# A change to a kernel

A Trainium2 kernel in Tile for eight cores. Each change is traced through the code before it is run; then its result is given, and at the end why.

## The reference

~~~python
import numpy as np
import jax
import jax.numpy as jnp
def _softmax(x, axis=-1):
    return jax.nn.softmax(x, axis=axis)
def _gelu(x):
    return jax.nn.gelu(x, approximate=True)
def _silu(x):
    return jax.nn.silu(x)
def _sigmoid(x):
    return jax.nn.sigmoid(x)
def _layernorm(x, axis=-1, eps=1e-05):
    m = jnp.mean(x, axis=axis, keepdims=True)
    v = jnp.var(x, axis=axis, keepdims=True)
    return (x - m) / jnp.sqrt(v + eps)
def _scatter_add(tgt, idx, src, axis=0):
    return tgt.at[idx].add(src)
def _segment_sum(src, seg, n):
    return jax.ops.segment_sum(src, seg, n)
kernel_name = 'mk_xattn_ffn_d1_seqx_r2_4f4bd9'
def setup_float32(seed: int=0):
    np.random.seed(seed)
    _w = jnp.asarray
    def _rec_inputs():
        import jax
        import jax.numpy as jnp
        _rk = jax.random.key(0)
        x = -0.000125 + 0.9999 * jax.random.normal(jax.random.fold_in(_rk, 1), (8, 512, 2048), jnp.float32)
        _lenS = 512 - jax.random.randint(jax.random.fold_in(_rk, 7), (8,), 0, max(1, 512 // 4) + 1, jnp.int32)
        _lenS2 = 512 - jax.random.randint(jax.random.fold_in(_rk, 8), (8,), 0, max(1, 512 // 4) + 1, jnp.int32)
        _ctx_4096P = jax.random.normal(jax.random.fold_in(_rk, 11), (8, 16, 2048), jnp.float32)
        _ctx_4096c = jax.random.dirichlet(jax.random.fold_in(_rk, 511), 0.3 * jnp.ones((16,), jnp.float32), (8, 512))
        _ctx_4096t = jnp.einsum('bsk,bkd->bsd', _ctx_4096c, _ctx_4096P)
        _ctx_4096t = _ctx_4096t * jax.lax.rsqrt(jnp.mean(jnp.square(_ctx_4096t)) + 1e-12) * 0.953939
        ctx_4096 = -1.52775e-05 + 0.999936 * (_ctx_4096t + 0.3 * jax.random.normal(jax.random.fold_in(_rk, 611), (8, 512, 2048), jnp.float32))
        return (x, ctx_4096)
    x, ctx_4096 = _rec_inputs()
    def _L0_xattn_setup():
        import jax, jax.numpy as jnp
        import numpy as np
        H = 8
        C = 2
        def _autocorrelation(Q, K, V):
            B, L, D = Q.shape
            d = D // H
            q = Q.reshape(B, L, H, d).transpose(0, 2, 1, 3)
            k = K.reshape(B, L, H, d).transpose(0, 2, 1, 3)
            v = V.reshape(B, L, H, d).transpose(0, 2, 1, 3)
            qf = jnp.fft.fft(q, axis=2)
            kf = jnp.fft.fft(k, axis=2)
            corr = jnp.fft.ifft(qf * jnp.conj(kf), axis=2).real
            topk = int(C * np.log(L))
            w, idx = jax.lax.top_k(corr.transpose(0, 1, 3, 2), topk)
            w = jax.nn.softmax(w, axis=-1)
            pos = jnp.arange(L)[:, None]
            out = jnp.zeros_like(v)
            for i in range(topk):
                g = jnp.minimum(idx[:, :, None, :, i] + pos, L - 1)
                out = out + w[:, :, None, :, i] * jnp.take_along_axis(v, g, axis=2)
            return out.transpose(0, 2, 1, 3).reshape(B, L, D)
        key = jax.random.key(0)
        k1, k2, k3 = jax.random.split(key, 3)
        B, L, D = (16, 256, 2048)
        Q = jax.random.normal(k1, (B, L, D), dtype=jnp.float32)
        K = jax.random.normal(k2, (B, L, D), dtype=jnp.float32)
        V = jax.random.normal(k3, (B, L, D), dtype=jnp.float32)
        return {'Q': Q, 'K': K, 'V': V}
    _L0_xattn_all = _L0_xattn_setup()
    _L0_xattn_in = {k: v for k, v in _L0_xattn_all.items() if k in ()}
    del _L0_xattn_all
    def _L0_ffn_setup():
        import jax, jax.numpy as jnp
        import numpy as np
        IN_F = 2048
        OUT_F = 2048
        RANK = 8
        NUM_EXPERTS = 64
        TOP_K = 16
        ROUTER_DIM = 16
        ALPHA = 32
        SCALING = ALPHA / TOP_K
        BOTTLENECK = NUM_EXPERTS * RANK
        key = jax.random.key(0)
        ks = jax.random.split(key, 5)
        x = jax.random.normal(ks[0], (4, 2048, IN_F), dtype=jnp.float32)
        bound_a = float(np.sqrt(6.0 / IN_F))
        A_w = jax.random.uniform(ks[1], (BOTTLENECK, IN_F), jnp.float32, -bound_a, bound_a)
        B_w = jax.random.normal(ks[2], (OUT_F, BOTTLENECK), dtype=jnp.float32) * 0.02
        Wq_w = jax.random.normal(ks[3], (ROUTER_DIM, IN_F), dtype=jnp.float32) * 0.02
        keys = jax.random.normal(ks[4], (NUM_EXPERTS, ROUTER_DIM), dtype=jnp.float32) * 0.01
        return {'x': x, 'A_w': A_w, 'B_w': B_w, 'Wq_w': Wq_w, 'keys': keys}
    _L0_ffn_all = _L0_ffn_setup()
    _L0_ffn_in = {k: v for k, v in _L0_ffn_all.items() if k in ('A_w', 'B_w', 'Wq_w', 'keys')}
    del _L0_ffn_all
    return {'x': x, 'ctx_4096': ctx_4096, 'L0_ffn_A_w': _L0_ffn_in['A_w'], 'L0_ffn_B_w': _L0_ffn_in['B_w'], 'L0_ffn_Wq_w': _L0_ffn_in['Wq_w'], 'L0_ffn_keys': _L0_ffn_in['keys']}
def reference_float32(x, ctx_4096, L0_ffn_A_w, L0_ffn_B_w, L0_ffn_Wq_w, L0_ffn_keys):
    import jax
    import jax.numpy as jnp
    def _L0_xattn_ref(Q, K, V):
        import jax, jax.numpy as jnp
        import numpy as np
        H = 8
        C = 2
        def _autocorrelation(Q, K, V):
            B, L, D = Q.shape
            d = D // H
            q = Q.reshape(B, L, H, d).transpose(0, 2, 1, 3)
            k = K.reshape(B, L, H, d).transpose(0, 2, 1, 3)
            v = V.reshape(B, L, H, d).transpose(0, 2, 1, 3)
            qf = jnp.fft.fft(q, axis=2)
            kf = jnp.fft.fft(k, axis=2)
            corr = jnp.fft.ifft(qf * jnp.conj(kf), axis=2).real
            topk = int(C * np.log(L))
            w, idx = jax.lax.top_k(corr.transpose(0, 1, 3, 2), topk)
            w = jax.nn.softmax(w, axis=-1)
            pos = jnp.arange(L)[:, None]
            out = jnp.zeros_like(v)
            for i in range(topk):
                g = jnp.minimum(idx[:, :, None, :, i] + pos, L - 1)
                out = out + w[:, :, None, :, i] * jnp.take_along_axis(v, g, axis=2)
            return out.transpose(0, 2, 1, 3).reshape(B, L, D)
        return _autocorrelation(Q, K, V)
    def _L0_ffn_ref(x, A_w, B_w, Wq_w, keys):
        import jax, jax.numpy as jnp
        import numpy as np
        IN_F = 2048
        OUT_F = 2048
        RANK = 8
        NUM_EXPERTS = 64
        TOP_K = 16
        ROUTER_DIM = 16
        ALPHA = 32
        SCALING = ALPHA / TOP_K
        BOTTLENECK = NUM_EXPERTS * RANK
        q = jnp.einsum('bsd,rd->bsr', x, Wq_w)
        scores = jnp.einsum('bsr,er->bse', q, keys)
        top_vals, top_idx = jax.lax.top_k(scores, TOP_K)
        top_w = jax.nn.softmax(top_vals, axis=-1)
        gate = jnp.sum(jax.nn.one_hot(top_idx, NUM_EXPERTS, dtype=top_w.dtype) * top_w[..., None], axis=-2)
        z = jnp.einsum('bsd,nd->bsn', x, A_w)
        z = z.reshape(*z.shape[:-1], NUM_EXPERTS, RANK)
        z_gated = (z * gate[..., None]).reshape(*z.shape[:-2], BOTTLENECK)
        out = jnp.einsum('bsn,on->bso', z_gated, B_w) * SCALING
        return out
    x = x + _L0_xattn_ref(_layernorm(x, axis=-1), ctx_4096, ctx_4096)
    x = x + _L0_ffn_ref(_layernorm(x, axis=-1), L0_ffn_A_w, L0_ffn_B_w, L0_ffn_Wq_w, L0_ffn_keys)
    return x
_drawn_inputs = setup_float32
def setup_float32(seed=0):
    import zlib
    import numpy as np
    out = dict(_drawn_inputs(seed))
    spreads = {}
    factors = {}
    for name, (base, spread) in spreads.items():
        noise = np.random.default_rng([zlib.crc32(name.encode()), seed]).standard_normal(out[name].shape)
        drawn = base * np.exp(spread * noise) if base else spread * noise
        out[name] = jnp.asarray(drawn.astype(out[name].dtype))
    for name, factor in factors.items():
        out[name] = (out[name] * factor).astype(out[name].dtype)
    return out
def setup_inputs():
    return {k: jnp.asarray(v).astype(jnp.bfloat16) for k, v in setup_float32(0).items()}
def reference(**inputs):
    out = reference_float32(**{k: v.astype(jnp.float32) for k, v in inputs.items()})
    return jax.tree.map(lambda v: v.astype(jnp.bfloat16), out)
~~~

## The kernel

This version passes the check below.

~~~python
import contextlib
import ml_dtypes
import numpy as np
import concourse.bass as bass
import concourse.tile as tile
from concourse import mybir
from concourse.replica_groups import get_dma_mask_from_physical
from concourse.libnrt import PhysicalAddress, logical_to_physical_core_id
F32 = mybir.dt.float32
I32 = mybir.dt.int32
F16 = mybir.dt.float16
BF16 = mybir.dt.bfloat16
ACT = mybir.ActivationFunctionType
ALU = mybir.AluOpType
AX = mybir.AxisListType
N = 512
D = 2048
CH = ((0, 256), (512, 512), (1024, 512), (1536, 512), (256, 256))
NCH = len(CH)
RSC = 64.0
def input_shard_spec():
    return {
        "x": (("core_a", "core_b", "hbm"), None, None),
        "ctx_4096": (("core_a", "core_b", "hbm"), None, None),
    }
def _mats():
    j = np.arange(256)
    f = np.arange(256)
    th0 = 2 * np.pi * f / N
    fs = f.astype(np.float64)
    fs[0] = 256
    ths = 2 * np.pi * fs / N
    th1 = 2 * np.pi * (f + 0.5) / N
    fwd = np.stack(
        [
            np.cos(np.outer(j + 0.5, th0)),
            np.sin(np.outer(j + 0.5, ths)),
            np.cos(np.outer(j + 0.5, th1)),
            np.sin(np.outer(j + 0.5, th1)),
        ]
    )
    cn = -2 * fwd[2].sum(0)
    c0 = np.zeros(256)
    c0[0] = 512
    tau = np.concatenate([np.arange(255, -1, -1), np.arange(256, N)]) - 1.0
    ir = 2 * np.cos(np.outer(th0, tau))
    ir[0] = 1
    ii = -2 * np.sin(np.outer(ths, tau))
    ii[0] = -np.cos(np.pi * tau)
    ic = np.concatenate([ir, ii]) * 1024 / N
    u = 256.0 - np.arange(256)
    w = 32 / (2 * N)
    a1 = 2 * np.cos(np.outer(th0, u))
    a1[0] = 1
    a2 = -2 * np.sin(np.outer(th1, u))
    b1 = -2 * np.sin(np.outer(ths, u))
    b1[0] = 0
    b2 = 2 * np.cos(np.outer(th1, u))
    b1[:, 0] = 0
    b2[:, 0] = 0
    ny = np.cos(np.pi * u)
    fwd = fwd.reshape(4, 2, 128, 256).transpose(2, 0, 1, 3)
    ic = ic.reshape(4, 128, N).transpose(1, 0, 2)
    inv = np.stack([np.concatenate([a1, a2]), np.concatenate([b1, b2])]) * w
    inv = inv.reshape(2, 4, 128, 256).transpose(2, 0, 1, 3)
    rows = np.concatenate([c0, cn, ny * w])[None]
    eye = np.eye(128)
    sq = np.stack([eye, -eye], axis=1)
    sqb = np.stack([eye, eye[::-1]], axis=1)
    h = np.float16
    return (
        np.ascontiguousarray(fwd).astype(h),
        np.ascontiguousarray(ic).astype(h),
        np.ascontiguousarray(inv).astype(h),
        rows.astype(h),
        np.ascontiguousarray(sq).astype(h),
        np.ascontiguousarray(sqb).astype(ml_dtypes.bfloat16),
    )
def kernel(tc, ins, outs):
    nc = tc.nc
    x, ctx = ins["x"], ins["ctx_4096"]
    Aw, Bw, Wq, keys = (ins["L0_ffn_" + k] for k in ("A_w", "B_w", "Wq_w", "keys"))
    out = outs[0]
    V, S, T, G, Y_ = nc.vector, nc.scalar, nc.tensor, nc.gpsimd, nc.sync
    pid = Y_.partition_id()
    h_fwd, h_ic, h_inv, h_rows, h_sq, h_sqb = [nc.inline_tensor(m, name=f"cmat{i}") for i, m in enumerate(_mats())]
    with tc.sbuf_pool(name="cst", bufs=1) as cst:
        rows = cst.tile([1, 768], F16, name="rows")
        sq = cst.tile([128, 2, 128], F16, name="sq")
        sqb = cst.tile([128, 2, 128], BF16, name="sqb")
        x1 = cst.tile([128, 4, D], BF16, name="x1")
        RT = cst.tile([128, 16, 65], F16, name="RT")
        keysn = cst.tile([64, 16], BF16, name="keysn")
        keysT = cst.tile([16, 64], F16, name="keysT")
        st1 = cst.tile([128, 4, 4, 6], F32, name="st1")
        xT = cst.tile([128, 4, 16, 129], BF16, name="xT")
        avg = cst.tile([128, 128], F16, name="avg")
        am = cst.tile([128, 64], F16, name="am")
        mv1 = cst.tile([128, 4, 2], F32, name="mv1")
        mh = cst.tile([128, 4], F32, name="mh")
        rs1 = cst.tile([128, 4], F32, name="rs1")
        nb1 = cst.tile([128, 4], F32, name="nb1")
        Ib, Jb = sqb[:, 0], sqb[:, 1]
        phf = tc.sbuf_pool(name="phf", bufs=1, side="right")
        pf = phf.__enter__()
        ph1 = tc.sbuf_pool(name="ph1", bufs=1)
        p1 = ph1.__enter__()
        fwd = p1.tile([128, 4, 2, 256], F16, name="fwd")
        ic = p1.tile([128, 4, N], F16, name="ic")
        inv = p1.tile([128, 2, 4, 256], F16, name="inv")
        v511 = p1.tile([1, D], BF16, name="v511")
        cxt = []
        ci = cst.tile([128, 8], I32, name="ci")
        ci2 = cst.tile([128, 16], I32, name="ci2")
        xi = cst.tile([128, 2], I32, name="xi")
        G.iota(xi[:], pattern=[[-128, 2]], base=255, channel_multiplier=-1)
        G.iota(ci2[:], pattern=[[-1024, 2], [1, 8]], base=2032, channel_multiplier=-8)
        G.iota(ci[:], pattern=[[-512, 2], [1, 4]], base=1016, channel_multiplier=-4)
        def gather(dst, src, idx):
            G.indirect_dma_start(out=dst, out_offset=None, in_=src, in_offset=bass.IndirectOffsetOnAxis(ap=idx, axis=0))
        def load_ctx(c):
            c0, w = CH[c]
            t = pf.tile([128, 4, w], BF16, name="cx", bufs=2)
            src = ctx[0].rearrange("t (c w) -> (t c) w", w=w)
            idx, per = (ci, 4) if w == 512 else (ci2, 8)
            for a in range(2):
                n = 128 - a
                j = a * per + c0 // w
                gather(t[0:n, a], src, idx[0:n, j : j + 1])
            Y_.dma_start(out=t[127:128, 1], in_=ctx[0, 511:512, c0 : c0 + w])
            Y_.dma_start(out=t[:, 2:4], in_=ctx[0, 255:511, c0 : c0 + w].rearrange("(a p) c -> p a c", p=128))
            return t
        xmq = pf.tile([128, 2, D], BF16, name="xmq")
        Y_.dma_start(out=xmq[:, 0], in_=x[0, 256:384, :])
        Y_.dma_start(out=xmq[:, 1], in_=x[0, 384:512, :])
        gather(x1[:, 0], x[0], xi[:, 0:1])
        cxt.append(load_ctx(0))
        gather(x1[:, 1], x[0], xi[:, 1:2])
        Y_.dma_start(out=rows[:], in_=h_rows[:, :])
        Y_.dma_start(out=v511[:], in_=ctx[0, 511:512, :])
        Y_.dma_start(out=keysn[:], in_=keys[:, :])
        Y_.dma_start(out=sq[:], in_=h_sq[:, :, :])
        for o in range(2):
            Y_.dma_start(out=fwd[:, 2 * o : 2 * o + 2], in_=h_fwd[:, 2 * o : 2 * o + 2])
        cxt.append(load_ctx(1))
        Y_.dma_start(out=ic[:], in_=h_ic[:, :, :])
        Y_.dma_start(out=inv[:], in_=h_inv[:, :, :, :])
        Y_.dma_start(out=x1[0:1, 2], in_=x[0, 511:512, :])
        Y_.dma_start(out=x1[1:128, 2], in_=x[0, 256:383, :])
        Y_.dma_start(out=x1[:, 3], in_=x[0, 383:511, :])
        Y_.dma_start(out=sqb[:], in_=h_sqb[:, :, :])
        wqn = xT[0:16, 3]
        Y_.dma_start(out=wqn[:, :, 0:128], in_=Wq[:, :].rearrange("r (a b) -> r a b", b=128))
        G.memset(mh[:], -0.5)
        G.memset(avg[:], 1.0 / 64)
        G.memset(xT[:, 0, :, 128:129], 1.0)
        G.memset(RT[:, :, 64:65], 1.0)
        pp = tc.psum_pool(name="pp", bufs=1, reuse_waits="tile")
        ps = pp.__enter__()
        def dft(dst, tag, ring, part, src, cs, scale, corr=None):
            m = 2 * ring + part
            def step(f):
                p = ps.tile([128, cs.stop - cs.start], F32, name=tag, bufs=2)
                fs = slice(f * 128, (f + 1) * 128)
                last = corr is None or (ring == 0 and f == 1)
                for k in range(2):
                    T.matmul(p[:], fwd[:, m, k, fs], src[:, k], start=(k == 0), stop=(k == 1 and last))
                if not last:
                    T.matmul(p[:], rows[0:1, 256 * ring + f * 128 : 256 * ring + (f + 1) * 128], v511[0:1, cs], start=False, stop=True)
                S.activation(dst[:, f], p[:], ACT.Copy, scale=scale)
            return [lambda: step(0), lambda: step(1)]
        def half(eng, tag, dst, a, b, c, d, add):
            t = (pf if tag == "ptmp" else p1).tile([128, 2, dst.shape[-1]], F16, name=tag, bufs=2)
            eng.tensor_mul(dst, a, b)
            eng.tensor_mul(t[:], c, d)
            (eng.tensor_add if add else eng.tensor_sub)(dst, dst, t[:])
        def xq(s):
            return x1[:, s] if s < 2 else xmq[:, s - 2]
        kk, Ps, cko = {}, {}, {}
        def keo(c):
            w, t = CH[c][1], cxt[c]
            ke = pf.tile([128, 2, w], F16, name="ke", bufs=2)
            ko = pf.tile([128, 2, w], F16, name="ko", bufs=2)
            E = V if c == 1 else G
            E.tensor_add(ke[:], t[:, 2:4], t[:, 0:2])
            E.tensor_sub(ko[:], t[:, 2:4], t[:, 0:2])
            cko[c] = ke, ko
        def kdft(c):
            c0, w = CH[c]
            cs = slice(c0, c0 + w)
            ke, ko = cko[c]
            kh = p1.tile([128, 9, w], F16, name="kh", bufs=3)
            Cp, Ck, Sk, Cn, Sn = kh[:, 0:3:2], kh[:, 1:3], kh[:, 3:5], kh[:, 5:7], kh[:, 7:9]
            kk[c] = Ck, Sk, Cp, Cn, Sn
            def fix():
                G.tensor_copy(kh[:, 0], kh[:, 1])
                G.tensor_copy(kh[0:1, 0], kh[0:1, 3])
                G.memset(kh[0:1, 3], 0.0)
            cc = dft(Ck, "mf", 0, 0, ke, cs, 1 / 32, corr=True)
            ss = dft(Sk, "mf", 0, 1, ko, cs, 1 / 32)
            s0 = ss[0]
            ss[0] = lambda: (s0(), fix())
            return cc + ss + dft(Cn, "mf", 1, 0, ke, cs, 1 / 32, corr=True) + dft(Sn, "mf", 1, 1, ko, cs, 1 / 32)
        def qpre(c):
            c0, w = CH[c]
            cs = slice(c0, c0 + w)
            qn = pf.tile([128, 4, w], F16, name="qn", bufs=1)
            for s in range(4):
                if c > 1 and s > 1:
                    S.activation(qn[:, s], xq(s)[:, cs], ACT.Identity, bias=nb1[:, s : s + 1], scale=rs1[:, s : s + 1])
                else:
                    V.tensor_scalar(qn[:, s], xq(s)[:, cs], rs1[:, s : s + 1], nb1[:, s : s + 1], ALU.mult, ALU.add)
            qe = pf.tile([128, 2, w], F16, name="qe", bufs=2)
            qo = pf.tile([128, 2, w], F16, name="qo", bufs=2)
            V.tensor_add(qe[:], qn[:, 2:4], qn[:, 0:2])
            ei = (V if c < 2 else G).tensor_sub(qo[:], qn[:, 2:4], qn[:, 0:2])
            qh = pf.tile([128, 2, 2, w], F16, name="qh", bufs=2)
            cko[c] = qe, qo, qh
            return ei
        def qdft(c):
            c0, w = CH[c]
            cs = slice(c0, c0 + w)
            qe, qo, qh = cko[c]
            return dft(qh[:, 0], "mf", 0, 0, qe, cs, 1 / 32) + dft(qh[:, 1], "mf", 0, 1, qo, cs, 1 / 32)
        def qprod(c):
            Ck, Sk, Cp, Cn, Sn = kk[c]
            qh = cko[c][2]
            P = p1.tile([128, 2, 2, CH[c][1]], F16, name="P", bufs=2)
            Ps[c] = P
            return [
                lambda: half(V, "ptmp", P[:, 0], qh[:, 0], Ck, qh[:, 1], Sk, True),
                lambda: half(V, "ptmp", P[:, 1], qh[:, 0], Sk, qh[:, 1], Cp, False),
            ]
        wts, tst = {}, {}
        def corr(c, i):
            cp = ps.tile([128, N], F32, name="cp", bufs=3)
            tst[c, i] = cp
            for k in range(4):
                T.matmul(cp[:], Ps[c][:, k // 2, k % 2, i * 128 : i * 128 + 128], ic[:, k], start=(k == 0), stop=(k == 3))
        def top(c, i):
            cp = tst[c, i]
            m16 = p1.tile([128, 16], F32, name="m16", bufs=3)
            scr = p1.tile([128, N], F32, name="scr", bufs=2)
            nb = p1.tile([128, 2], F32, name="sm", bufs=3)
            ew = p1.tile([128, N], F16, name="ew", bufs=3)
            V.max(m16[:, 0:8], cp[:])
            V.tensor_scalar(nb[:, 0:1], m16[:, 0:1], -1.0, None, ALU.mult)
            V.match_replace(scr[:], m16[:, 0:8], cp[:], -3.0e38)
            S.activation(ew[:], cp[:], ACT.Exp, bias=nb[:, 0:1])
            V.max(m16[:, 8:16], scr[:])
            tst[c, i] = cp, ew, m16, nb[:, 1:2]
        def maskw(c, i):
            cp, ew, m16, lz = tst[c, i]
            sg = p1.tile([128, N], F16, name="sg", bufs=3)
            dg = p1.tile([128, 2, 128], F16, name="dg", bufs=3)
            V.scalar_tensor_tensor(sg[:], cp[:], m16[:, 11:12], ew[:], ALU.is_ge, ALU.mult, accum_out=lz)
            V.reciprocal(lz, lz)
            S.activation(dg[:], sq[:], ACT.Copy, scale=lz)
            tst[c, i] = sg, dg
        def flip(c, i):
            sg, dg = tst[c, i]
            if i == 0:
                wts[c] = p1.tile([128, 4, CH[c][1]], F16, name="wt", bufs=2)
            wp = ps.tile([128, 4, 128], F32, name="wp", bufs=1)
            for o in range(2):
                for a in range(2):
                    M = sg[:, 256 + a * 128 : 384 + a * 128]
                    F = sg[:, a * 128 : a * 128 + 128]
                    T.matmul(wp[:, 2 * o + a], M, dg[:, 0], start=True, stop=False)
                    T.matmul(wp[:, 2 * o + a], F, dg[:, o], start=False, stop=True)
            S.activation(wts[c][:, :, i * 128 : i * 128 + 128], wp[:], ACT.Copy)
        bk = {}
        def wdft(c):
            c0, w = CH[c]
            cs = slice(c0, c0 + w)
            wt = wts[c]
            wh = p1.tile([128, 4, 2, w], F16, name="wh", bufs=2)
            bk[c] = wh
            r = []
            t2 = "mf" if c == NCH - 1 else "mb"
            for ring in (1, 0):
                r += dft(wh[:, 2 * ring], "mb", ring, 0, wt[:, 0:2], cs, 1.0)
                r += dft(wh[:, 2 * ring + 1], t2, ring, 1, wt[:, 2:4], cs, 1.0)
            return r
        def yprod(c):
            w = CH[c][1]
            Ck, Sk, Cp, Cn, Sn = kk[c]
            wh = bk[c]
            Y = p1.tile([128, 4, 2, w], F16, name="Y", bufs=2)
            bk[c] = Y
            zt = p1.tile([128, 2, w], F16, name="gtmp", bufs=2)
            return [
                lambda: G.tensor_mul(Y[:, 1], Cn, wh[:, 3]),
                lambda: half(V, "ytmp", Y[:, 3], Cn, wh[:, 2], Sn, wh[:, 3], True),
                lambda: G.tensor_mul(zt[:], Sn, wh[:, 2]),
                lambda: half(V, "ytmp", Y[:, 2], Cp, wh[:, 1], Sk, wh[:, 0], False),
                lambda: G.tensor_sub(Y[:, 1], Y[:, 1], zt[:]),
                lambda: half(V, "ytmp", Y[:, 0], Ck, wh[:, 0], Sk, wh[:, 1], True),
            ]
        def inverse(c):
            c0, w = CH[c]
            Y = bk[c]
            tab = p1.tile([128, 2, 2, w], F16, name="tab", bufs=2)
            bk[c] = tab
            def step(ab, i):
                isl = slice(i * 128, (i + 1) * 128)
                pa = ps.tile([128, w], F32, name="mb", bufs=2)
                if ab == 0:
                    T.matmul(pa[:], rows[0:1, 512 + i * 128 : 640 + i * 128], Y[0:1, 2, 0], start=True, stop=False)
                for k in range(4):
                    T.matmul(pa[:], inv[:, ab, k, isl], Y[:, 2 * ab + k // 2, k % 2], start=(k == 0 and ab == 1), stop=(k == 3))
                S.activation(tab[:, ab, i], pa[:], ACT.Copy)
            return [lambda ab=ab, i=i: step(ab, i) for ab in (1, 0) for i in range(2)]
        def finish(c):
            c0, w = CH[c]
            cs = slice(c0, c0 + w)
            tab = bk[c]
            ts = p1.tile([128, 2, w], F16, name="ts", bufs=1)
            if c == NCH - 1:
                with tc.high_priority():
                    V.tensor_add(ts[:, 0], tab[:, 0, 0], tab[:, 1, 0])
                    V.tensor_add(x1[:, 0, cs], x1[:, 0, cs], ts[:, 0])
                    turn(c, ((0,),))
                V.tensor_add(ts[:, 1], tab[:, 0, 1], tab[:, 1, 1])
            else:
                V.tensor_add(ts[:], tab[:, 0], tab[:, 1])
            V.tensor_sub(tab[:, 0], tab[:, 0], tab[:, 1])
            (V if c >= NCH - 2 else G).tensor_copy(tab[0:1, 0, 0], v511[0:1, cs])
            a = 1 if c == NCH - 1 else 0
            V.tensor_add(x1[:, a:2, cs], x1[:, a:2, cs], ts[:, a:2])
            rest = lambda: (G if c <= NCH - 2 else V).tensor_add(x1[:, 2:4, cs], x1[:, 2:4, cs], tab[:, 0])
            if c != NCH - 2:
                rest()
            return rest
        def turn(c, groups=((0, 1), (2, 3)), pool=None, tag="mf"):
            c0, w = CH[c]
            nk = w // 128
            for rr in groups:
                nr = len(rr)
                tp = (pool or ps).tile([128, nr, nk, 128], BF16, name=tag, bufs=2)
                for i, r in enumerate(rr):
                    for k in range(nk):
                        ch = c0 + k * 128
                        T.transpose(tp[:, i, k], x1[:, r, ch : ch + 128], Jb if r < 2 else Ib)
                S.copy(xT[:, rr[0] : rr[0] + nr, c0 // 128 : c0 // 128 + nk, 0:128], tp[:])
        late = [CH[-1][0] // 128 + i for i in range(CH[-1][1] // 128)]
        KO = [k for k in range(16) if k not in late] + late
        hd = {}
        def scores(r, ks):
            sp = hd[r][0]
            for k in ks:
                xk = xT[:, r, k, 0:128]
                if r != 2:
                    T.matmul(sp[:, 128:256], xk, xk, start=(k == KO[0]), stop=False)
                T.matmul(sp[:, 0:65], xk, RT[:, k], start=(r == 2 and k == KO[0]), stop=(k == KO[-1]))
        def zt(r, n):
            zp = hd[r][1]
            if r == 2:
                return hd[r][1 + n // 2][:, n % 2]
            return zp[:, n] if r > 0 or n < 3 else hd[r][2]
        def zs(r, ks, ns=range(4)):
            nt = 128 if r > 0 else 129
            whole = ks == KO or r == 2
            for n in ns:
                for k in ks:
                    T.matmul(
                        zt(r, n),
                        AT[:, k, n * 128 : (n + 1) * 128],
                        xT[:, r, k, 0:nt],
                        start=((whole or n in (0, 3)) and k == KO[0]),
                        stop=((whole or n >= 2) and k == KO[-1]),
                    )
        def centre():
            p = ps.tile([128, 64], F32, name="mf", bufs=2)
            for k in range(16):
                T.matmul(p[:], avg[:], RT[:, k, 0:64], start=(k == 0), stop=(k == 15))
            S.activation(am[:], p[:], ACT.Copy, scale=64.0 / D)
            G.tensor_sub(RT[:, :, 0:64], RT[:, :, 0:64], am[:].unsqueeze(1).to_broadcast([128, 16, 64]))
        with tc.high_priority():
            sq1 = cst.tile([128, 4], F32, name="sq1")
            def sums(src, mean, square):
                n = src.shape[-1]
                for f, scale, acc in ((ACT.Copy, 1.0 / n, mean), (ACT.Square, n**-0.5, square)):
                    jk = pf.tile([128, 4, 512], F16, name="qn", bufs=1)
                    jk = jk[:].rearrange("p a b -> p (a b)")[:, 0:n]
                    S.activation(jk, src, f, scale=scale, accum_out=acc)
            sums(xq(3), mv1[:, 3, 0:1], sq1[:, 3:4])
            sums(xq(1)[:, 1536:2048], sq1[:, 0:1], sq1[:, 1:2])
            G.memset(st1[:, 1, 3, 0:4:3], 256.0)
            for s, n in ((2, 4), (0, 4), (1, 3)):
                for g in range(n):
                    V.bn_stats(st1[:, s, g], xq(s)[:, g * 512 : (g + 1) * 512])
                if s == 1:
                    V.tensor_copy(st1[:, 1, 3, 1:6:3], sq1[:, 0:1].to_broadcast([128, 2]))
                    V.scalar_tensor_tensor(sq1[:, 1:2], sq1[:, 0:1], sq1[:, 0:1], sq1[:, 1:2], ALU.mult, ALU.subtract)
                    V.tensor_scalar(st1[:, 1, 3, 2:6:3], sq1[:, 1:2].to_broadcast([128, 2]), -256.0, None, ALU.mult)
                V.bn_aggr(mv1[:, s], st1[:, s])
            V.scalar_tensor_tensor(sq1[:, 2:3], mv1[:, 3, 0:1], mv1[:, 3, 0:1], sq1[:, 3:4], ALU.mult, ALU.subtract)
            V.tensor_scalar(mv1[:, 3, 1:2], sq1[:, 2:3], -1.0, None, ALU.mult)
            V.tensor_scalar(rs1[:], mv1[:, :, 1], 1e-5, None, ALU.add)
            powi = G.tensor_tensor(rs1[:], rs1[:], mh[:], op=ALU.pow)
            nbi = V.scalar_tensor_tensor(nb1[:], mv1[:, :, 0], -1.0, rs1[:], ALU.mult, ALU.mult)
        def run(steps):
            for f in steps:
                f()
        def span(steps, i, n):
            return steps[len(steps) * i // n : len(steps) * (i + 1) // n]
        def router_weights():
            kp = ps.tile([16, 64], BF16, name="mb", bufs=2)
            T.transpose(kp[:], keysn[:], Ib[0:64, 0:64])
            V.tensor_copy(keysT[:], kp[:])
            for g in range(2):
                rp = ps.tile([128, 8, 64], F32, name="mb", bufs=2)
                for k in range(8):
                    T.matmul(rp[:, k], wqn[:, g * 8 + k, 0:128], keysT[:], start=True, stop=True)
                S.activation(RT[:, g * 8 : g * 8 + 8, 0:64], rp[:], ACT.Copy, scale=RSC)
        def load_weights():
            phf.__exit__(None, None, None)
            phw = tc.sbuf_pool(name="phw", bufs=1, side="right", reuse_waits="tile")
            pw = phw.__enter__()
            AT = pw.tile([128, 16, N], BF16, name="AT")
            BT = pw.tile([128, 4, D], BF16, name="BT")
            Y_.dma_start_transpose(out=AT[:], in_=Aw[:, :])
            Y_.dma_start_transpose(out=BT[:], in_=Bw[:, :])
            return phw, AT, BT
        if True:
            keo(0)
            with tc.issue_after(powi.ins):
                run(kdft(0))
            qi = qpre(0)
            run(qdft(0))
            run(qprod(0))
            warm = ps.tile([128, 2, 128], F32, name="wp", bufs=1)
            for _ in range(70):
                T.matmul(warm[:], avg[:], avg[:].unsqueeze(1).to_broadcast([128, 2, 128]), start=True, stop=True)
            with tc.issue_after(qi.ins):
                keo(1)
            for c in range(NCH - 1):
                nt = CH[c][1] // 128
                nxt, prv = c + 1 < NCH, c > 0
                if c == 0:
                    corr(c, 0)
                ks = kdft(c + 1) if nxt else []
                ws = wdft(c - 1) if prv else []
                ys, qs, iv, qp = [], [], [], []
                for i in range(nt):
                    if i + 1 < nt:
                        corr(c, i + 1)
                    top(c, i)
                    if i == 0:
                        run(ws)
                        run(ks[:2])
                    if i == nt // 2 - 1:
                        run(ks[2:])
                        if prv:
                            ys = yprod(c - 1)
                            run(ys[:2])
                        if nxt:
                            qi = qpre(c + 1)
                            qs = qdft(c + 1)
                    if i == nt // 2:
                        run(qs)
                        run(ys[2:4])
                    if i > 0:
                        flip(c, i - 1)
                    if i == nt - 1:
                        run(ys[4:])
                        if nxt:
                            qp = qprod(c + 1)
                            run(qp[:1])
                        if prv:
                            iv = inverse(c - 1)
                            run(iv[:2])
                    maskw(c, i)
                run(qp[1:])
                run(iv[2:])
                flip(c, nt - 1)
                if nxt:
                    corr(c + 1, 0)
                if prv:
                    finish(c - 1)
                    turn(c - 1)
                if c == 0:
                    router_weights()
                if c + 2 < NCH:
                    with tc.issue_after((qi if c > 0 else powi).ins):
                        cxt.append(load_ctx(c + 2))
                        keo(c + 2)
                if c + 2 == NCH:
                    phw, AT, BT = load_weights()
            c = NCH - 1
            corr(c, 1)
            top(c, 0)
            ws = wdft(c - 1)
            run(ws[:4])
            top(c, 1)
            run(ws[4:])
            maskw(c, 0)
            maskw(c, 1)
            flip(c, 0)
            flip(c, 1)
            ys = yprod(c - 1)
            run(ys)
            iv = inverse(c - 1)
            ws = wdft(c)
            run(ws[:1] + iv[:1] + ws[1:4] + iv[1:2] + ws[4:])
            run(iv[2:])
            run(yprod(c))
            centre()
            rest = finish(c - 1)
            turn(c - 1, ((0,),))
            run(inverse(c))
            hd[0] = (
                ps.tile([128, 256], F32, name="cp", bufs=3),
                ps.tile([128, 3, 129], F32, name="cp", bufs=3),
                ps.tile([128, 129], F32, name="cp", bufs=3),
            )
            scores(0, KO[:14])
            zs(0, KO[:10])
            rest()
            finish(c)
            scores(0, KO[14:])
            hd[2] = [ps.tile([128, 256], F32, name="mb", bufs=2), ps.tile([128, 2, 128], F32, name="mb", bufs=2)]
        ph1.__exit__(None, None, None)
        with tc.sbuf_pool(name="ph2", bufs=1, reuse_waits="tile") as p2:
            quarters = [(0, 512), (512, 1024), (1024, 1536), (1536, 2048)]
            order = (0, 2, 1, 3)
            pieces = {r: quarters for r in order}
            pieces[0] = [(0, 256), (256, 512)] + quarters[1:]
            land = {(r, lo): p2.tile([128, 7, hi - lo], BF16, name=f"land{r}_{lo}") for r in order for lo, hi in pieces[r]}
            lands = [t[:] for t in land.values()]
            os = [p2.tile([128, D], BF16, name=f"o{r}") for r in range(4)]
            mv2 = p2.tile([128, 4, 5], F32, name="mv2")
            asum = p2.tile([128, 4], F32, name="asum")
            gates_of = {}
            queue, held = [], []
            def gates(r):
                sp = hd[r][0]
                sc = p2.tile([128, 3, 64], F32, name="scs", bufs=2)
                m8 = p2.tile([128, 20], F32, name="m8", bufs=2)
                jk = p2.tile([128, 128], F32, name="jk", bufs=1)
                sqs, nm, rr, r2, mu = (mv2[:, r, i : i + 1] for i in range(5))
                if r != 2:
                    V.tensor_tensor_reduce(jk[:], sp[:, 128:256], Ib, RSC * RSC / D, RSC * RSC * 1e-5, ALU.mult, ALU.add, sqs)
                else:
                    V.reduce_sum(sqs, pr[:], axis=AX.X)
                    V.tensor_scalar(sqs, sqs, RSC * RSC * 1e-5, None, ALU.add)
                V.tensor_scalar(nm, sp[:, 64:65], -RSC * RSC / D / D, None, ALU.mult)
                V.scalar_tensor_tensor(rr, sp[:, 64:65], nm, sqs, ALU.mult, ALU.add)
                G.tensor_tensor(rr, rr, mh[:, 0:1], op=ALU.pow)
                V.tensor_scalar(mu, sp[:, 64:65], -64.0 / D, None, ALU.mult)
                dmu = p2.tile([128, 128], F16, name="dmu", bufs=1)
                V.tensor_scalar(dmu[:], sq[:, 0], mu, None, ALU.mult)
                mp = ps.tile([128, 512], F32, name="wp", bufs=1)[:, 0:128]
                T.matmul(mp, avg[:], dmu[:], start=True, stop=True)
                V.max(m8[:, 0:8], sp[:, 0:64])
                V.tensor_scalar(sc[:, 0], sp[:, 0:64], m8[:, 0:1], None, ALU.subtract)
                V.match_replace(sc[:, 1], m8[:, 0:8], sp[:, 0:64], -3.0e38)
                m2i = V.max(m8[:, 8:16], sc[:, 1])
                ex = S.activation(sc[:, 2], sc[:, 0], ACT.Exp, scale=rr)
                mub = p2.tile([128, 128], F32, name="mub", bufs=2)
                with tc.issue_after(ex.ins):
                    S.copy(mub[:], mp)
                with tc.issue_after(m2i.ins):
                    V.tensor_scalar(r2, rr, 2.0 * RSC, None, ALU.mult)
                V.scalar_tensor_tensor(sc[:, 1], sp[:, 0:64], m8[:, 15:16], sc[:, 2], ALU.is_ge, ALU.mult, accum_out=m8[:, 17:18])
                V.reciprocal(m8[:, 18:19], m8[:, 17:18])
                ge = p2.tile([128, 64, 8], BF16, name="ge", bufs=2)
                gi = V.tensor_scalar(ge[:], sc[:, 1].unsqueeze(2).to_broadcast([128, 64, 8]), m8[:, 18:19], r2, ALU.mult, ALU.mult)
                gp = ps.tile([128, 512], F32, name="wp", bufs=1)[:].rearrange("p (n t) -> p n t", n=4)
                gef = ge[:].rearrange("p e r -> p (e r)")
                for n in range(4):
                    T.matmul(gp[:, n], gef[:, n * 128 : (n + 1) * 128], Ib, start=True, stop=True)
                gates_of[r] = mub, gp, gi.ins
            def ffn(r, between):
                mub, gp, gi = gates_of[r]
                zf = p2.tile([128, 4, 128], F32, name="zf", bufs=1)
                zg = p2.tile([128, 4, 128], BF16, name="zg", bufs=2)
                cut = 2 if r > 0 else 4
                for m in range(0, 4, cut):
                    for n in range(m, m + cut):
                        z = zt(r, n)
                        a = z[:, 128:129] if r == 0 else asum[:, n : n + 1]
                        with tc.issue_after(gi) if n > 0 else contextlib.nullcontext():
                            V.scalar_tensor_tensor(zf[:, n], mub[:], a, z[:, 0:128], ALU.mult, ALU.add)
                    for n in range(m, m + cut, 2):
                        zi = V.tensor_mul(zg[:, n : n + 2], zf[:, n : n + 2], gp[:, n : n + 2])
                if r == 0:
                    with tc.issue_after(zi.ins):
                        V.tensor_copy(asum[:, 0:3], hd[0][1][:, :, 128])
                        V.tensor_copy(asum[:, 3:4], hd[0][2][:, 128:129])
                o = os[r]
                for q in range(4):
                    cuts = [c for c in pieces[r] if c[0] // 512 == q]
                    for lo, hi in cuts:
                        early = q == 1 or (r == 0 and lo == 0)
                        po = ps.tile([128, hi - lo], F32, name="cp" if early else "mf", bufs=3 if early else 2)[:]
                        with tc.issue_after(pi.ins) if (r == 0 and 0 < lo <= 1024) or (r == 2 and lo == 512) else contextlib.nullcontext():
                            for n in range(4):
                                pi = T.matmul(po, zg[:, n], BT[:, n, lo:hi], start=(n == 0), stop=(n == 3 and r >= 2))
                        if r < 2:
                            pi = T.matmul(po, Jb, x1[:, r, lo:hi], start=False, stop=True)
                            S.copy(o[:, lo:hi], po)
                        else:
                            V.tensor_add(o[:, lo:hi], po, x1[:, r, lo:hi])
                        send(o[:, lo:hi], land[r, lo])
                        queue.append((o[:, lo:hi].unsqueeze(1), slice(0, 1), r, slice(lo, hi)))
                        held.append((land[r, lo][:], slice(1, 8), r, slice(lo, hi)))
                        if r > 0 or q >= 1:
                            n = 1 if r > 0 or q == 1 else 4
                            if r == 0 and q == 1:
                                queue[:0] = held[:1]
                            else:
                                queue.extend(held[:n])
                            del held[:n]
                        for st in queue:
                            store(*st)
                        queue.clear()
                    if q == 0 and r == 0:
                        q0i = pi
                        with tc.issue_after(pi.ins):
                            scores(2, KO[10:])
                    if q == 1:
                        between()
                    if q == 2 and r == 0:
                        hd[2].append(ps.tile([128, 2, 128], F32, name="cp", bufs=3))
                    if q == 2 and r == 0:
                        with tc.issue_after(q0i.ins):
                            zs(2, KO[14:], (0,))
                            zs(2, KO, (1,))
                    if q == 3 and r == 0:
                        zs(2, KO, (2, 3))
                for st in held:
                    store(*st)
                held.clear()
            def store(src, ranks, r, cols):
                if r < 2:
                    parts = [(0, 128, 128 - 128 * r)]
                elif r == 3:
                    parts = [(0, 128, 383)]
                else:
                    parts = [(0, 1, 511), (1, 112, 256), (113, 15, 368)]
                for p0, n, t0 in parts:
                    Y_.dma_start(
                        out=out[ranks, t0 : t0 + n, cols].rearrange("b t c -> t b c"),
                        in_=src[p0 : p0 + n],
                        cond=(pid == 0),
                    )
            sent = [0]
            def send(src, dst):
                sem = cc.sems[sent[0]]
                for arm in tc.SwitchCoreId([mybir.EngineType.Pool], n=256):
                    rank = arm.logical % 8
                    l0 = arm.logical - rank
                    pas = [
                        PhysicalAddress.from_phys(logical_to_physical_core_id(l0 + k, arm.node_id_4), node_id=arm.node_id_4)
                        for k in range(8)
                    ]
                    pa = pas[0]
                    masks = [get_dma_mask_from_physical(p.phys, pa.phys) for p in pas]
                    if rank == 0:
                        if sent[0] == 0:
                            cc.wait_entry_barrier(synchronizes=lands)
                        cc.wait_inc(sem, sum(m.bit_count() for m in masks[1:]), acquire=[dst[:]])
                    else:
                        cc.remote_dma(
                            dst[:, rank - 1],
                            src,
                            remote_sem=sem,
                            pid=pa.pnc,
                            routing_id=pa.rid,
                            local_sem=cc.sems[len(lands)],
                            dma_engine_mask=masks[rank],
                        )
                        if sent[0] == len(lands) - 1:
                            cc.wait_inc(cc.sems[len(lands)], masks[rank].bit_count() * len(lands), acquire_for_writing=[t[:] for t in os])
                sent[0] += 1
            with tc.collective(replica_groups=[list(range(8))], shared_outs=lands, sems=len(lands) + 1) as cc:
                gates(0)
                zs(0, KO[10:])
                j2 = os[3][:, 0:512]
                pr = cst.tile([128, 4], F32, name="pr")
                for i in range(4):
                    S.activation(j2, x1[:, 2, i * 512 : (i + 1) * 512], ACT.Square, scale=RSC / D**0.5, accum_out=pr[:, i : i + 1])
                turn(NCH - 2, ((2, 3), (1,)))
                turn(NCH - 1, ((2,), (1,), (3,)))
                scores(2, KO[:10])
                zs(2, KO[:14], (0,))
                for r, nx in zip(order, order[1:] + (None,)):
                    if nx is None:
                        ffn(r, lambda: None)
                        break
                    if nx != 2:
                        tag, n = ("cp", 3) if nx == 1 else ("mb", 2)
                        hd[nx] = (ps.tile([128, 256], F32, name=tag, bufs=n), ps.tile([128, 4, 128], F32, name=tag, bufs=n))
                    def between():
                        if nx != 2:
                            scores(nx, KO)
                        gates(nx)
                    ffn(r, between)
                    if r > 0:
                        zs(nx, KO)
        pp.__exit__(None, None, None)
        phw.__exit__(None, None, None)
~~~

## The check

Each version is built for the chip and then run in the instruction-level simulator with its race detector on. The run must end, and the outputs must be finite and agree with the reference within bounds. A version can fail by a data race, a semaphore race, a deadlock, NaN or inf, wrong values, a read of memory that it has not written, or a refusal by the build. The simulator fills memory that was never written with NaN and refuses most reads of bytes that still belong to an earlier tile. Tile gives a tile its slot at its first write; tiles of one tag take their slots in the order in which the code first writes them, while other ready work may be reordered; a deadlock over slots is found when the kernel is built.

## Change 1, to the kernel above

~~~diff
--- before.py
+++ after.py
@@ -593,12 +593,13 @@
                 for q in range(4):
                     cuts = [c for c in pieces[r] if c[0] // 512 == q]
                     for lo, hi in cuts:
+                        by_add = r >= 2 or (r == 0 and q >= 2)
                         early = q == 1 or (r == 0 and lo == 0)
                         po = ps.tile([128, hi - lo], F32, name="cp" if early else "mf", bufs=3 if early else 2)[:]
                         with tc.issue_after(pi.ins) if (r == 0 and 0 < lo <= 1024) or (r == 2 and lo == 512) else contextlib.nullcontext():
                             for n in range(4):
-                                pi = T.matmul(po, zg[:, n], BT[:, n, lo:hi], start=(n == 0), stop=(n == 3 and r >= 2))
-                        if r < 2:
+                                pi = T.matmul(po, zg[:, n], BT[:, n, lo:hi], start=(n == 0), stop=(n == 3 and by_add))
+                        if not by_add:
                             pi = T.matmul(po, Jb, x1[:, r, lo:hi], start=False, stop=True)
                             S.copy(o[:, lo:hi], po)
                         else:
~~~

### Trace

1. The diff has one hunk, inside `ffn`. (a) A new Python bool `by_add = r >= 2 or (r == 0 and q >= 2)`, set per piece. (b) The `stop` flag of the fourth `zg`/`BT` matmul becomes `n == 3 and by_add`; it touches `po` (tag "cp" or "mf"). (c) The branch `if r < 2` becomes `if not by_add`, so pieces with r=0 and q=2, 3 leave the `Jb` matmul plus `S.copy` and take `V.tensor_add(o[:, lo:hi], po, x1[:, r, lo:hi])`. No tag, shape, semaphore or slice is altered.

2. Values of `by_add`, run by hand. `order` is (0, 2, 1, 3). For r=0: q=0 pieces (0,256) and (256,512) False, q=1 piece (512,1024) False, q=2 piece (1024,1536) True, q=3 piece (1536,2048) True. For r=2 and r=3 always True; for r=1 always False. So exactly two pieces change, columns 1024 to 2047 of `os[0]`.

3. Does the accumulation group still close? For r=0, q=2 the four matmuls run with start on n=0 and stop on n=3, and no fifth follows. For q=0 the stop is still on the `Jb` matmul. Each group has one start and one stop, in an fp32 tile of at most [128, 512], 2048 bytes, one bank. This closes.

4. Is `pi` still bound where it is used? `pi` is assigned in the `for n` loop in every piece, so after q=2 it names the fourth matmul. The guard `r == 0 and 0 < lo <= 1024` at lo=1024 uses the `pi` of q=1, which is the `Jb` matmul as before. At lo=1536 the null context is taken. `q0i` is taken at q=0, unchanged. For r=2, lo=512 the prior piece is r=2, lo=0. Nothing is unbound, and no edge points forward.

5. Is the new operand set legal? VectorE reads `po` in PSUM, one tensor input from PSUM, and `x1[:, 0, lo:hi]` bf16 in SBUF, all 128 partitions, writing bf16 SBUF. The Trainium skill's PSUM page allows VectorE at most one PSUM tensor input, and that holds. Both operands start in partition 0, so no quadrant mismatch arises. Closed.

6. Can ordering break? `po` is released after its reader, now VectorE instead of ScalarE; the "mf" tag keeps 2 slots in the same first-write order. `send` reads `o[:, lo:hi]` through a tracked tile, so it follows the add. Both old and new forms read `x1[:, 0]`, whose last writer is `finish(c)`. The add depends on matmuls of `zg` and `BT` and on writers of `x1[:, 0]` that precede it, so no cycle over slots appears.

7. Are the rows of `po` and of `x1[:, 0]` the same tokens? `G.iota(xi[:], pattern=[[-128, 2]], base=255, channel_multiplier=-1)` gives xi[p, 0] = 255 - p. `gather(x1[:, 0], x[0], xi[:, 0:1])` therefore puts token 255 - p in partition p: partition 0 holds 255, partition 64 holds 191, partition 127 holds 128.

8. Token order of `po`: `turn` transposes with `Jb if r < 2 else Ib`, and `sqb = np.stack([eye, eye[::-1]], axis=1)` makes `Jb` the reversal. As the skill's TensorE page states, the transpose is `in.T @ identity`; with the reversal, column t of `xT[:, 0]` is partition 127 - t, which is token 255 - (127 - t) = 128 + t. `zs` keeps that as the free index, and `zg[:, n]` as stationary operand puts t on the partitions of `po`. So partition 0 of `po` is token 128, and partition 127 is token 255.

9. Does the store agree? `parts = [(0, 128, 128 - 128 * r)]` gives t0=128 for r=0: partition t goes to token 128 + t. That matches `po`. The dropped matmul `T.matmul(po, Jb, x1[...])` computed Jb.T @ x1, row t = x1 partition 127 - t, which is token 128 + t. The new add uses partition t, which is token 255 - t. Token 128 gets the residual of token 255, token 191 that of token 192. 127 - t equals t for no integer t, so all 128 rows are wrong.

10. For r=2 and r=3 the add is aligned, since `Ib` was used in `turn`; that shows the add is sound only for unflipped rows.

11. Weighing: scheduling, PSUM groups and legality hold by steps 3 to 6. Steps 7 to 9 give a certain fault on every schedule: tokens 128 to 255, columns 1024 to 2047, on every rank get a swapped residual. The input is about unit normal per token, so the error is of order one, while staying finite. The forecast is wrong values.

Verdict before the run: it gives wrong values (chance of passing: 2 in 100).

### Result

The version gave wrong values.

~~~text
AssertionError: relative error 4.289508e-01 > 2e-2
assert 0.42895075396326393 < 0.02
~~~

## Why change 1 failed

Another version passed the same check. Against the failing version:

~~~diff
--- before.py
+++ after.py
@@ -593,17 +593,26 @@
                 for q in range(4):
                     cuts = [c for c in pieces[r] if c[0] // 512 == q]
                     for lo, hi in cuts:
-                        by_add = r >= 2 or (r == 0 and q >= 2)
                         early = q == 1 or (r == 0 and lo == 0)
                         po = ps.tile([128, hi - lo], F32, name="cp" if early else "mf", bufs=3 if early else 2)[:]
-                        with tc.issue_after(pi.ins) if (r == 0 and 0 < lo <= 1024) or (r == 2 and lo == 512) else contextlib.nullcontext():
-                            for n in range(4):
-                                pi = T.matmul(po, zg[:, n], BT[:, n, lo:hi], start=(n == 0), stop=(n == 3 and by_add))
-                        if not by_add:
-                            pi = T.matmul(po, Jb, x1[:, r, lo:hi], start=False, stop=True)
-                            S.copy(o[:, lo:hi], po)
+                        if r == 0 and q == 3:
+                            for h in (lo, lo + 256):
+                                ph = po[:, h - lo : h - lo + 256]
+                                for n in range(4):
+                                    T.matmul(ph, zg[:, n], BT[:, n, h : h + 256], start=(n == 0), stop=False)
+                                T.matmul(ph, Jb, x1[:, r, h : h + 256], start=False, stop=True)
+                                S.copy(o[:, h : h + 256], ph)
+                                if h == lo:
+                                    zs(2, KO, range(2, 4))
                         else:
-                            V.tensor_add(o[:, lo:hi], po, x1[:, r, lo:hi])
+                            with tc.issue_after(pi.ins) if (r == 0 and 0 < lo <= 1024) or (r == 2 and lo == 512) else contextlib.nullcontext():
+                                for n in range(4):
+                                    pi = T.matmul(po, zg[:, n], BT[:, n, lo:hi], start=(n == 0), stop=(n == 3 and r >= 2))
+                            if r < 2:
+                                pi = T.matmul(po, Jb, x1[:, r, lo:hi], start=False, stop=True)
+                                S.copy(o[:, lo:hi], po)
+                            else:
+                                V.tensor_add(o[:, lo:hi], po, x1[:, r, lo:hi])
                         send(o[:, lo:hi], land[r, lo])
                         queue.append((o[:, lo:hi].unsqueeze(1), slice(0, 1), r, slice(lo, hi)))
                         held.append((land[r, lo][:], slice(1, 8), r, slice(lo, hi)))
@@ -629,8 +638,6 @@
                         with tc.issue_after(q0i.ins):
                             zs(2, KO[14:], (0,))
                             zs(2, KO, (1,))
-                    if q == 3 and r == 0:
-                        zs(2, KO, (2, 3))
                 for st in held:
                     store(*st)
                 held.clear()
~~~

The message reports a relative error of 4.289508e-01 against a limit of 2e-2; the figure is a number, not NaN or inf. `by_add` is true for r=0 with q=2 and q=3, so columns 1024 to 2047 of `os[0]` come from `V.tensor_add(o[:, lo:hi], po, x1[:, r, lo:hi])`, which adds partition t to partition t.

The two operands hold rows in opposite order. `xi` is 255 - p, so `x1[:, 0]` holds token 255 - p at partition p. `turn` transposes rows r < 2 with `Jb`, the reversed identity, so `xT[:, 0]` and `zg` hold token 128 + t at index t of their last (free) dimension, `po` holds it at partition t, and `store` writes from t0=128. Token 128 + t therefore gets the residual of token 255 - t. In the passing kernel the matmul `T.matmul(po, Jb, x1[:, r, lo:hi], ...)` reversed `x1` before the sum.

The repair deletes `by_add` and restores the `Jb` matmul with `S.copy` for every r < 2 piece, in two halves of 256 columns for r=0, q=3. That cures the fault. It also moves the `zs` call for r=2, n=2 and 3, between those halves, which changes the issue order but not which token a partition holds. The add is legal and ordered, so a chip would compute the same misplaced sums (not run); the code settles this.

The trace in hindsight. The forecast was right. Steps 7 to 9 decided it: `xi` gives 255 - p, `Jb` turns that into 128 + t, `t0` is 128, and 127 - t = t has no integer solution, so all 128 rows are misplaced. The result confirms step 11's finite error: one eighth of all outputs (128 of 512 tokens, 1024 of 2048 columns) carry a swapped residual. If the message's error is a root-mean-square ratio, independent residuals that made up the whole output would give the square root of 2/8, which is 0.5, so 0.43 is of a plausible size. The failure came at the value comparison, after the run had ended, which agrees with the closings of steps 3 to 6.

To carry over. When a matmul by a permutation matrix that adds a residual is replaced with an elementwise add, work out which token each partition holds in both operands, from the gather index through the transpose matrix to the store offset.
